# A change to a kernel

A Trainium2 kernel in raw Bass. Each change is traced through the code before it is run; then its result is given, and at the end why.

## The inputs

From the reference program:

~~~python
kernel_name = 'mk_hybrid_d1_jaxref_r8_07c625'
~~~

The reference program's inputs, by name, type and shape:

~~~text
L0_attn_a_x: float32 [16, 256, 128]
L0_attn_a_wq: float32 [128, 128]
L0_attn_a_wk: float32 [128, 128]
L0_attn_a_wv: float32 [128, 128]
L0_attn_b_w_q: float32 [16, 64, 128]
L0_attn_b_w_k: float32 [16, 64, 128]
L0_attn_b_w_v: float32 [16, 64, 128]
L0_attn_b_w_o: float32 [1024, 128]
L0_ffn_W1: float32 [8, 128, 512]
L0_ffn_b1: float32 [8, 512]
L0_ffn_W2: float32 [8, 512, 128]
L0_ffn_b2: float32 [8, 128]
L0_ffn_Wr: float32 [128, 8]
L0_ffn_br: float32 [8]
~~~

## The kernel

This version passes the check below. Parts that the changes do not touch are left out, as marked.

~~~python
from contextlib import ExitStack
import numpy as np
import concourse.bass as bass
from concourse import mybir
F32 = mybir.dt.float32
F32R = mybir.dt.float32r
BF16 = mybir.dt.bfloat16
I32 = mybir.dt.int32
ALU = mybir.AluOpType
ACT = mybir.ActivationFunctionType
AX = mybir.AxisListType
P = 128
NB, M, D = 16, 256, 128
TPB = M // P
NT = NB * TPB
H, DK = 16, 64
NPAIR = H // 2
E, F = 8, 512
FC = F // P
GROUPS = 2
GB = NB // GROUPS
GT = GB * TPB
NJ = GT + E - 1
NL = GROUPS * NJ
DI = D + 1
# ... lines 26 to 28 left out
RING = 4
EPS = 1e-5
SCALE_A = float(1.0 / np.sqrt(np.float32(D)))
# ... lines 32 to 35 left out
C_ID, C_UP, C_ONE = 0, P, 2 * P
# ... lines 37 to 40 left out
C_W = C_TILE + NJ * E
def one_pass(ap):
    return ap.bitcast(F32R)
def ds(i, n=1):
    return bass.ds(i, n)
def fixed(v):
    return isinstance(v, int)
def wait(eng, sem, value):
    if not fixed(value) or value > 0:
        eng.wait_ge(sem, value)
def turns(eng, body, first, last, n=2):
    assert first % n == 0 and last % n == 0
    with eng.Fori(first // n, last // n) as turn:
        for u in range(n):
            body(turn * n + u, u)
def peeled(body, first, last, n=2):
# ... lines 57 to 59 left out
S_BANKS, T_BANK, QK_BANK, OUT_BANK, V_BANK = (0, 1, 2, 3), 4, 5, 6, 7
ONCE_BANK = S_BANKS[1]
def expert_steps(eng, step, first=0, beside=None):
# ... lines 63 to 71 left out
def has(b, n=NB):
    return not fixed(b) or 0 <= b < n
def build(nc, ids, x, wqk_a, wv_a, rope, w_q, w_k, wv_b, w_o, W1, b1t, W2, b2, Wr, br, cst, out):
    ctx = ExitStack()
    with ctx:
        def sb(name, shape, dt=F32):
            return ctx.enter_context(nc.sbuf_tensor(name, shape, dt))
        def sem(name):
            return ctx.enter_context(nc.semaphore(name))
        xs_dram = [nc.dram_tensor(f"xs_dram{k}", [P * NJ, DI], F32, kind="Internal").ap() for k in range(4)]
        yt_dram = [nc.dram_tensor(f"yt_dram{k}", [NONE + P * NJ, D], F32, kind="Internal").ap() for k in range(4)]
        X = sb("X", [P, NT, D])
        CST = sb("CST", [P, C_W])
        ident = CST[:, C_ID:C_ID + P]
# ... lines 86 to 92 stand in the diff
        WVBh, WVBl = (sb(n, [P, H * DK]) for n in ("WVBh", "WVBl"))
        WO = sb("WO", [P, NPAIR, D])
        W1S = sb("W1S", [P, E, W1W])
# ... lines 96 to 98 left out
        LN = {}
        for n in "AFB":
            LN[n] = {
# ... lines 102 to 104 left out
                "s_stats": sem(f"ln{n}_stats"), "s_mv": sem(f"ln{n}_mv"), "s_var": sem(f"ln{n}_var"),
                "s_rstd": sem(f"ln{n}_rstd"), "s_out": sem(f"ln{n}_out"),
            }
        TOK = sb("TOK", [P, NT, DI])
        XY = sb("XY", [P, NL, DI])
        lent = XY[:, NJ:NL, :].rearrange("p j d -> p (j d)")
        xs1 = sb("xs1", [P, 2, D])
        w1b1 = sb("w1b1", [P, 2, W1W])
        xnT = sb("xnT", [P, 2, M])
        rot = w1b1[:, :, 0:2 * M]
# ... lines 115 to 120 stand in the diff
        xh, xl = (sb(n, [P, 2, M]) for n in ("xh", "xl"))
        nbb, rsb, rib = (sb(n, [P, 4, TPB]) for n in ("nbb", "rsb", "rib"))
        pb = sb("pb", [P, 4, 3 * P])
# ... lines 124 to 133 left out
        GATE = sb("GATE", [P, NT])
        IDS = sb("IDS", [P, NT + NJ], I32)
        POS = sb("POS", [P, NT], I32)
        TE = sb("TE", [P, NL], I32)
        r_mx = sb("r_mx", [P, GT])
        r_sh = sb("r_sh", [P, GT, E])
        r_ex = sb("r_ex", [P, GT, E])
        r_den = sb("r_den", [P, GT])
        r_eq = sb("r_eq", [P, GT, E])
        r_best = sb("r_best", [P, GT])
        r_ps = sb("r_ps", [P, 2 * E * GT])
        r_hot = sb("r_hot", [P, E, GT], BF16)
        r_inc = sb("r_inc", [P, E, GT])
        r_exc = sb("r_exc", [P, E, GT])
        r_cnt = sb("r_cnt", [P, E], I32)
        r_cnts = sb("r_cnts", [P, E], I32)
        r_nt = sb("r_nt", [P, E])
        r_cum = sb("r_cum", [P, E])
        r_base = sb("r_base", [P, E])
        r_pos = sb("r_pos", [P, GT])
        r_posi = sb("r_posi", [P, GT], I32)
        r_tile = sb("r_tile", [P, GT], I32)
        r_tilef = sb("r_tilef", [P, GT])
        r_cmp = sb("r_cmp", [P, NJ, E])
        r_te = sb("r_te", [P, NJ])
        xsT = pb[:, 3, 0:2 * P].rearrange("p (a t) -> p a t", a=2)
        PS = ctx.enter_context(nc.psum_tensor("PS", [P, 8, 512], F32))
        s_cst, s_x0, s_x1, s_wa, s_wb, s_wr, s_w1, s_w2, s_xs0 = (
            sem(n) for n in ("cst_in", "x_first_in", "x_rest_in", "w_attn_a_in", "w_attn_b_in", "w_router_in",
                             "w1_in", "w2_in", "xs_zeroed"))
        s_castb, s_zero = sem("consts_cast"), sem("zeros_set")
        (a_xT_ps, a_xT, a_qk_ps, a_qks, a_sin, a_rot, a_rope, a_v_ps, a_v, a_scores, a_max, a_nb, a_exp, a_rinv, a_pT_ps, a_pT,
         a_out_ps, a_x) = (sem("a_" + n) for n in (
# ... lines 167 to 172 stand in the diff
        last_gathered = [sem(f"last_gathered{q}") for q in range(4)]
        s_ids = sem("numbers_in")
        xs_in = [[sem(f"xs_in{k}_{c}") for c in range(len(XCHUNKS))] for k in range(4)]
        returned, lent_returned = [sem(f"returned{k}") for k in range(4)], sem("lent_returned")
        f_in, f_xT_ps, f_xT, f_w, f_h_ps, f_gelu, f_y_ps, f_y = (
            sem("f_" + n) for n in ("in", "xT_ps", "xT", "w", "h_ps", "gelu", "y_ps", "y"))
        b_wh, b_wl = (sem(n) for n in ("b_wh", "b_wl"))
        b_comb, b_xT_ps, b_xT, b_xl, b_v_ps, b_v, b_out_ps, b_x = (
            sem("b_" + n) for n in ("comb", "xT_ps", "xT", "xl", "v_ps", "v", "out_ps", "x"))
        b_qk_ps, b_qk, b_s_ps, b_nb, b_exp, b_rinv, b_p, b_pT_ps, b_pT, b_av, b_y = (
            sem("b_h" + n) for n in ("qk_ps", "qk", "s_ps", "nb", "exp", "rinv", "p", "pT_ps", "pT", "av", "y"))
        dve_waited, pool_waited = sem("dve_waited"), sem("pool_waited")
        x_done, s_out = sem("x_done"), sem("out_stored")
        block = ctx.enter_context(nc.Block())
        @block.sync
        def _(sp):
# ... lines 189 to 212 left out
            for k in range(4):
# ... lines 214 to 218 left out
                if k % 2 == 1:
                    for kk in (k - 1, k):
# ... lines 221 to 224 left out
                        t0 = GT * (kk % GROUPS)
# ... lines 226 to 235 left out
        def _(pool):
# ... lines 237 to 241 left out
            def rstd(ln, n, slot):
                pool.wait_ge(ln["s_var"], n + 1)
                nc.gpsimd.tensor_tensor(ln["rstd"][:, slot, :], ln["var"][:, slot, :], half[:, :],
                                        ALU.pow).then_inc(ln["s_rstd"], 1)
            def scatter(k, t):
                tile = GT * (k % GROUPS) + t
                nc.gpsimd.indirect_dma_start(
                    out=xs_dram[k], out_offset=bass.IndirectOffsetOnAxis(ap=POS[:, tile:tile + 1], axis=0),
                    in_=TOK[:, tile, :], in_offset=None).then_inc(scattered[k], 16)
            def before_scatters(k):
                pool.wait_ge(r_step, STEPS * (k + 1))
                pool.wait_ge(r_tok, GB * (k + 1))
                pool.wait_ge(s_xs0, 64)
            def give_back(k):
                for j in range(NJ):
                    if k == 1 and j == LENT:
                        attn_b(0, 0)
                    tile = NJ * (k % GROUPS) + j
                    pool.wait_ge(f_y, NJ * k + j + 1)
                    nc.gpsimd.indirect_dma_start(
                        out=yt_dram[k],
                        out_offset=bass.IndirectOffsetOnAxis(ap=XY[:, tile, D:DI].bitcast(I32), axis=0),
# ... lines 264 to 273 stand in the diff
                    wait(pool, a_rope, b)
                    if fixed(b) and b == 0:
# ... lines 276 to 287 stand in the diff
                scatter(1, t)
            def attn_b(s, u, more=None):
                hb, fb, gb, v = s - 1, s - 2, s - 3, (u + 1) % 2
                for q in range(QUADS):
                    b, t = (hb, q - 1) if q >= 1 else (fb, QUADS - 1)
                    for i in range(4):
                        if has(b):
# ... lines 295 to 298 left out
                            nc.gpsimd.tensor_scalar(pb[:, i, P:3 * P], pb[:, i, P:3 * P],
                                                    rib[:, i, 1:2], 1.0, ALU.mult, ALU.mult).then_inc(b_p, 1)
                        if more is not None:
                            more(4 * q + i)
                    if q == 0 and has(gb):
                        pool.wait_ge(LN["F"]["s_out"], gb + (NB + 1))
                        nc.gpsimd.tensor_copy(TOK[:, ds(TPB * gb, TPB), 0:D], LN["F"]["out"][:, v, :, :]).then_inc(r_tok, 1)
# ... lines 306 to 327 left out
        def _(act):
            def router_copy(n, slot, bank):
# ... lines 330 to 336 stand in the diff
                    act.wait_ge(a_xT_ps, b + 1)
                    wait(act, a_v_ps, b - 1)
# ... lines 339 to 346 stand in the diff
                    act.wait_ge(a_pT_ps, b + 1)
                    wait(act, a_out_ps, b - 1)
                    nc.scalar.copy(pTa[:, v, :, :], PS[:, 3, :].rearrange("p (t m) -> p t m", t=TPB)).then_inc(a_pT, 1)
                b = s - 1
# ... lines 351 to 357 stand in the diff
                    wait(act, a_pT_ps, b - 1)
                    wait(act, a_rinv, b - 1)
                    for i in range(TPB):
                        last = nc.scalar.activation(pa[:, u, i, :], PS[:, 2, i * M:(i + 1) * M], ACT.Exp,
                                                    bias=nba[:, u, i:i + 1], scale=SCALE_A,
# ... lines 363 to 365 left out
                if has(b):
                    act.wait_ge(a_v_ps, b + 1)
                    wait(act, a_out_ps, b - 1)
                    nc.scalar.copy(va[:, v, :, :], PS[:, 5, 0:TPB * D].rearrange("p (t d) -> p t d", t=TPB)).then_inc(a_v, 1)
            def route(k):
                act.wait_ge(r_step, STEPS * k + SHIFT_STEP)
                nc.scalar.activation(r_ex[:, :, :], r_sh[:, :, :], ACT.Exp).then_inc(r_exp, 1)
            def experts(layer):
# ... lines 374 to 376 left out
                def step(s, u):
                    w, v = u % 2, (u + 1) % 2
                    j = s - 2
                    if has(j, NL):
                        act.wait_ge(f_xT_ps, n0 + (j + 1))
                        wait(act, f_h_ps, ring(j))
                        nc.scalar.copy(xsT[:, w, :], PS[:, 2 + w, 0:P]).then_inc(f_xT, 1)
                    j = s - 3
                    if has(j, NL):
                        act.wait_ge(f_h_ps, n0 + (j + 1))
                        wait(act, f_y_ps, ring(j))
                        for c in range(FC):
                            last = nc.scalar.activation(hT[:, v, c, :], PS[:, v, c * P:(c + 1) * P], ACT.Gelu,
                                                        bias=w1b1[:, v, F + c:F + c + 1])
                        last.then_inc(f_gelu, 1)
# ... lines 392 to 400 left out
            def attn_b(s, u, q0=0, q1=QUADS):
                hb, fb, gb, v = s - 1, s - 2, s - 3, (u + 1) % 2
                def exp(b, hh):
# ... lines 404 to 407 left out
                    r, bank = hh % 4, S_BANKS[hh % 4]
                    nc.scalar.activation(pb[:, r, 0:P], PS[:, bank, 0:P], ACT.Exp, bias=nbb[:, r, 0:1],
                                         scale=-1.0, accum_out=rsb[:, r, 0:1])
                    nc.scalar.activation(pb[:, r, P:3 * P], PS[:, bank, P:3 * P], ACT.Exp,
                                         bias=nbb[:, r, 1:2], scale=-1.0,
# ... lines 413 to 422 left out
                for q in range(q0, q1):
# ... lines 424 to 436 left out
                    if q == 3 and has(s):
                        act.wait_ge(b_xT_ps, s + 1)
                        nc.scalar.copy(one_pass(xh[:, u, :]), PS[:, ONCE_BANK, 0:M]).then_inc(b_xT, 1)
# ... lines 440 to 446 left out
                    if has(bb):
                        y_copy(bb, pair, QK_BANK)
# ... lines 449 to 459 stand in the diff
            experts(0)
            peeled(attn_b, 1, 4)
            turns(act, attn_b, 4, 12)
            route(2)
            turns(act, attn_b, 12, 16)
# ... lines 465 to 467 left out
        def _(dve):
# ... lines 469 to 472 left out
            def bn_stats(ln, n, tile, slot):
                dve.sem_inc(dve_waited)
                for i in range(TPB):
                    last = nc.vector.bn_stats(ln["stats"][:, slot, i, :], X[:, ds(tile + i), :])
                last.then_inc(ln["s_stats"], 1)
            def bn_aggr(ln, n, slot):
                dve.wait_ge(ln["s_stats"], n + 1)
                dve.sem_inc(dve_waited)
                for i in range(TPB):
                    last = nc.vector.bn_aggr(ln["mv"][:, slot, i, :], ln["stats"][:, slot, i, :])
                last.then_inc(ln["s_mv"], 1)
            def norm_var(ln, n, slot):
                dve.wait_ge(ln["s_mv"], n + 1)
                nc.vector.tensor_scalar(ln["var"][:, slot, :], ln["mv"][:, slot, :, 1], EPS, None,
                                        ALU.add).then_inc(ln["s_var"], 1)
            def norm_stats(ln, n, tile, slot):
                bn_stats(ln, n, tile, slot)
                bn_aggr(ln, n, slot)
                norm_var(ln, n, slot)
            def norm_apply(ln, n, tile, slot):
                dve.wait_ge(ln["s_rstd"], n + 1)
                for i in range(TPB):
                    last = nc.vector.tensor_scalar(ln["out"][:, slot, i, :], X[:, ds(tile + i), :],
                                                   ln["mv"][:, slot, i, 0:1], ln["rstd"][:, slot, i:i + 1],
                                                   ALU.subtract, ALU.mult)
                last.then_inc(ln["s_out"], 1)
            def logits(n, tile, bank):
                dve.wait_ge(r_lg_ps, n + 1)
# ... lines 501 to 508 stand in the diff
                    dve.wait_ge(s_x1, 16)
                b = s - 4
                if has(b):
                    dve.wait_ge(a_out_ps, b + 1)
                    dve.wait_ge(a_rinv, b + 1)
                    for i in range(TPB):
                        last = nc.vector.scalar_tensor_tensor(
# ... lines 516 to 538 stand in the diff
                    if fixed(b) and b == 0:
# ... lines 540 to 553 stand in the diff
                    dve.wait_ge(a_sin, b + 1)
# ... lines 555 to 566 stand in the diff
                done = [STEPS * k]
# ... lines 568 to 626 stand in the diff
                def ring(j):
                    return n0 if fixed(j) and j < 2 else n0 + (j - 1)
                def step(s, u):
                    v, w, r = (u + 1) % 2, u % 2, u % RING
                    if has(s - 2, NL):
                        e = dve.value_load(TE[0:1, ds(s - 2)], min_val=0, max_val=E - 1)
                    j = s - 5
                    if has(j, NL):
                        n = n0 + j
                        dve.wait_ge(f_y_ps, n + 1)
                        nc.vector.tensor_tensor(XY[:, ds(j), 0:D], PS[:, 6 + v, 0:D],
                                                w2b2[:, (u - 5) % RING, FC * D:W2W], ALU.add).then_inc(f_y, 1)
                    j = s - 2
                    if has(j, NL):
                        n = n0 + j
                        if fixed(j) and j == 0 and layer == 0:
                            dve.wait_ge(s_w1, 32)
                            dve.wait_ge(s_w2, 16 * (FC + 1))
                        wait(dve, f_h_ps, ring(j))
                        wait(dve, f_gelu, ring(j))
                        nc.vector.tensor_copy(w1b1[:, w, :], W1S[:, ds(e), :])
                        wait(dve, f_y, n0 if fixed(j) and j < RING else n0 + (j - (RING - 1)))
                        nc.vector.tensor_copy(w2b2[:, (u - 2) % RING, :], W2S[:, ds(e), :]).then_inc(f_w, 1)
                    j = s
                    if has(j, NL):
                        for kk in range(GROUPS):
                            for c, (j0, _) in enumerate(XCHUNKS):
                                if fixed(j) and j == (kk * NJ if kk else j0):
# ... lines 655 to 661 stand in the diff
            def weight_parts(q):
                c = slice(q % 2 * 512, q % 2 * 512 + 512)
                dve.wait_ge(b_wh, q + 1)
                nc.vector.tensor_tensor(one_pass(WQKl[:, q // 2, c]), WQKB[:, q // 2, c], WQKh[:, q // 2, c],
                                        ALU.subtract).then_inc(b_wl, 1)
            def combine(tile, s_inc):
                for i in range(TPB):
                    last = nc.vector.scalar_tensor_tensor(
# ... lines 670 to 673 left out
            def attn_b(s, u, q0=0, q1=QUADS):
# ... lines 675 to 684 left out
                def reciprocal(b, hh):
                    cnt = b * H + hh
                    dve.wait_ge(b_exp, cnt + 1)
                    wait(dve, b_p, cnt - 3)
                    nc.vector.reciprocal(rib[:, hh % 4, :], rsb[:, hh % 4, :]).then_inc(b_rinv, 1)
# ... lines 690 to 693 left out
                for q in range(q0, q1):
# ... lines 695 to 728 left out
                    if q == 0 and has(gb):
                        dve.wait_ge(r_tok, gb + (NB - 1))
# ... lines 731 to 739 left out
                    if q == 3 and has(fb):
                        dve.wait_ge(b_x, fb + 1)
                        bn_stats(LN["F"], fb + NB, TPB * fb, u)
                        bn_aggr(LN["F"], fb + NB, u)
                        norm_var(LN["F"], fb + NB, u)
# ... lines 745 to 755 stand in the diff
            dve.wait_ge(b_wh, 5)
            nc.vector.tensor_tensor(one_pass(WVBl[:, :]), WVB, WVBh[:, :], ALU.subtract).then_inc(b_wl, 1)
            peeled(attn_b, 1, 4)
            turns(dve, attn_b, 4, 8)
            peeled(attn_b, 8, 12)
            route(2)
            turns(dve, attn_b, 12, 16)
            peeled(attn_b, 16, 19)
            experts(1)
            dve.wait_ge(gathered[2], 16)
            for q in range(8):
# ... lines 767 to 771 left out
        def _(pe):
            mm, tr = nc.tensor.matmul, nc.tensor.transpose
# ... lines 774 to 777 left out
            def router_T(n, slot, bank):
                pe.wait_ge(LN["F"]["s_out"], n + 1)
                for i in range(TPB):
                    last = tr(PS[:, bank, i * P:(i + 1) * P], LN["F"]["out"][:, slot, i, :], ident)
                last.then_inc(r_xT_ps, 1)
            def router(n, slot, bank):
                pe.wait_ge(r_xT, n + 1)
                for i in range(TPB):
# ... lines 786 to 792 stand in the diff
                    pe.wait_ge(LN["A"]["s_out"], b + 1)
                    wait(pe, a_xT, b)
                    for i in range(TPB):
                        last = tr(PS[:, 4, i * P:(i + 1) * P], LN["A"]["out"][:, v, i, :], ident)
                    last.then_inc(a_xT_ps, 1)
                b = s - 5
                if has(b):
                    if fixed(b) and b == 0:
                        pe.wait_ge(s_wr, 32)
# ... lines 802 to 813 left out
                if has(b):
                    if fixed(b) and b == 0:
                        pe.wait_ge(s_wa, 48)
# ... lines 817 to 826 stand in the diff
                    pe.wait_ge(a_rope, b + 1)
                    wait(pe, a_exp, b)
                    for i in range(TPB):
# ... lines 830 to 842 stand in the diff
                    pe.wait_ge(a_v, b + 1)
                    wait(pe, a_x, b)
                    for i in range(TPB):
                        for kc in range(TPB):
# ... lines 847 to 864 stand in the diff
                def ring(j):
                    return n0 if fixed(j) and j < 2 else n0 + (j - 1)
                def step(s, u):
                    v, w, r = (u + 1) % 2, u % 2, u % RING
                    j = s - 1
                    if has(j, NL):
                        n = n0 + j
                        pe.wait_ge(f_in, n + 1)
                        wait(pe, f_xT, ring(j))
                        tr(PS[:, 2 + v, 0:P], xs1[:, v, :], ident).then_inc(f_xT_ps, 1)
                    j = s - 3
                    if has(j, NL):
                        n = n0 + j
                        pe.wait_ge(f_xT, n + 1)
                        pe.wait_ge(f_w, n + 1)
                        wait(pe, f_gelu, ring(j))
                        for c in range(FC):
                            last = mm(PS[:, v, c * P:(c + 1) * P], w1b1[:, v, c * P:(c + 1) * P], xsT[:, v, :],
                                      start=True, stop=True)
                        last.then_inc(f_h_ps, 1)
                    j = s - 4
                    if has(j, NL):
                        n = n0 + j
                        pe.wait_ge(f_gelu, n + 1)
                        wait(pe, f_y, ring(j))
                        for c in range(FC):
                            last = mm(PS[:, 6 + w, 0:D], hT[:, w, c, :], w2b2[:, r, c * D:(c + 1) * D],
                                      start=c == 0, stop=c == FC - 1)
                        last.then_inc(f_y_ps, 1)
# ... lines 894 to 897 left out
            def attn_b(s, u, q0=0, q1=QUADS):
# ... lines 899 to 926 left out
                for q in range(q0, q1):
# ... lines 928 to 989 left out
                    if has(hb):
                        if q == 1 and has(gb):
                            pe.wait_ge(r_xT, gb + (NB + 1))
                        if q == 2 and has(gb):
                            pe.wait_ge(r_lg, gb + (NB + 1))
                        if q == 3 and has(s):
                            pe.wait_ge(b_xl, s + 1)
                        scores(n, 0)
                        scores(n, 1)
# ... lines 999 to 1009 stand in the diff
            peeled(attn_b, 1, 4)
            turns(pe, attn_b, 4, 12)
            route(2)
            turns(pe, attn_b, 12, 16)
            peeled(attn_b, 16, 19)
# ... lines 1015 to 1021 stand in the diff
def tables():
    i = np.arange(D // 2, dtype=np.float32)
    theta = np.power(np.float32(10000.0), (np.float32(-2.0) * (i - np.float32(1.0)) / np.float32(D)).astype(np.float32))
    ang = (np.arange(M, dtype=np.float32)[:, None] * theta[None, :].astype(np.float32)).astype(np.float32)
    cos, sin = np.cos(ang).T, np.sin(ang).T
    rope = np.zeros((P, 2, 2, M), np.float32)
# ... lines 1028 to 1037 left out
    cst[:, C_SCAN:C_SCAN + E * GT] = (np.arange(E * GT) % GT != 0)
    cst[:, C_TILE:C_TILE + NJ * E] = np.arange(NJ * E) // E
    return rope.reshape(P, 2, 2 * M), cst
def kernel(**inputs):
# ... lines 1042 to 1048 stand in the diff
                          NONE + np.arange(P * NJ).reshape(P, NJ)], axis=1).astype(np.int32)
# ... lines 1050 to 1058 stand in the diff
        "w_o": a["attn_b_w_o"],
        "W1": a["ffn_W1"],
        "b1t": a["ffn_b1"].reshape(E, FC, P).transpose(2, 0, 1),
# ... lines 1062 to 1075 left out
~~~

## The check

Each version is built for the chip and then run in the instruction-level simulator with its race detector on. The run must end, and the outputs must be finite and agree with the reference within bounds. A version can fail by a data race, a semaphore race, a deadlock, NaN or inf, wrong values, a read of memory that it has not written, or a refusal by the build. The simulator fills memory that was never written with NaN and refuses most reads of bytes that still belong to an earlier tile.

## Change 1, to the kernel above

~~~diff
--- before.py
+++ after.py
@@ -86,7 +86,7 @@
         upperb = sb("upperb", [P, P], BF16)
         onesb = sb("onesb", [P, P], BF16)
         half = sb("half", [P, TPB])
-        WQK = sb("WQK", [P, 4, D])
+        WQK = sb("WQK", [P, 2, D])
         WVA = sb("WVA", [P, D])
         ROPE = sb("ROPE", [P, 2, 2 * M])
         WQKh, WQKl = (sb(n, [P, 2, H * DK]) for n in ("WQKh", "WQKl"))
@@ -115,6 +115,7 @@
         qks = lent[:, 4 * TPB * M:4 * TPB * M + 2 * M]
         qk = sb("qk", [P, 2, 2, M])
         va = sb("va", [P, 2, TPB, D])
+        nbF = sb("nbF", [P, 2, TPB])
         mxa, nba, rsa, ria = (sb(n, [P, 2, TPB]) for n in ("mxa", "nba", "rsa", "ria"))
         pa = lent[:, 0:2 * TPB * M].rearrange("p (a b m) -> p a b m", a=2, b=TPB)
         pTa = lent[:, 2 * TPB * M:4 * TPB * M].rearrange("p (a b m) -> p a b m", a=2, b=TPB)
@@ -167,6 +168,7 @@
              "xT_ps", "xT", "qk_ps", "qks", "sin", "rot", "rope", "v_ps", "v", "scores", "max", "nb", "exp", "rinv", "pT_ps", "pT",
              "out_ps", "x"))
         r_xT_ps, r_xT, r_tok, r_lg_ps, r_lg = (sem("r_" + n) for n in ("xT_ps", "xT", "tok", "lg_ps", "lg"))
+        s_nbF = sem("lnF_shift")
         r_step, r_exp, r_pre_ps = (sem("r_" + n) for n in ("step", "exp", "pre_ps"))
         scattered = [sem(f"scattered{k}") for k in range(4)]
         gathered = [sem(f"gathered{k}") for k in range(4)]
@@ -264,10 +266,10 @@
                         in_=XY[:, tile, 0:D], in_offset=None).then_inc(
                             lent_returned if k == 1 and j < LENT else returned[k], 16)
             def attn_a(s, u):
+                if has(s - 4):
+                    rstd(LN["F"], s - 4, u)
                 if has(s):
                     rstd(LN["A"], s, u)
-                if has(s - 4):
-                    rstd(LN["F"], s - 4, u)
                 b = s - 1
                 if has(b):
                     pool.wait_ge(a_qks, b + 1)
@@ -276,12 +278,14 @@
                         pool.wait_ge(s_wa, 48)
                     nc.gpsimd.tensor_tensor(rot[:, 1, :], qks[:, :], ROPE[:, 1, :], ALU.mult).then_inc(a_sin, 1)
             peeled(attn_a, 0, 8)
-            turns(pool, attn_a, 8, 14)
-            for s in range(14, NB + 5):
+            turns(pool, attn_a, 8, ROUTE0_AT - 1)
+            attn_a(ROUTE0_AT - 1, 0)
+            for s in range(ROUTE0_AT, NB + 5):
                 attn_a(s, s % 2)
-                if s == 14:
+                if s == ROUTE0_AT + 2:
                     before_scatters(0)
-                for t in range(3 * (s - 14), min(3 * (s - 13), GT)):
+                t0 = sum(SCATTERS_A[:s - ROUTE0_AT])
+                for t in range(t0, t0 + SCATTERS_A[s - ROUTE0_AT]):
                     scatter(0, t)
             before_scatters(1)
             for t in range(GT):
@@ -330,7 +334,7 @@
                 act.wait_ge(r_xT_ps, n + 1)
                 wait(act, r_lg_ps, n - 1)
                 nc.scalar.copy(fT[:, slot, :], PS[:, bank, 0:M]).then_inc(r_xT, 1)
-            def attn_a(s, u):
+            def attn_a(s, u, beside=None):
                 v = (u + 1) % 2
                 b = s - 1
                 if has(b):
@@ -339,8 +343,6 @@
                     nc.scalar.copy(xnT[:, v, :], PS[:, 4, 0:M]).then_inc(a_xT, 1)
                 b = s - 5
                 if has(b):
-                    act.wait_ge(LN["F"]["s_out"], b + 1)
-                    nc.scalar.copy(TOK[:, ds(TPB * b, TPB), 0:D], LN["F"]["out"][:, v, :, :]).then_inc(r_tok, 1)
                     router_copy(b, v, 7)
                 b = s - 3
                 if has(b):
@@ -351,7 +353,23 @@
                 if has(b):
                     act.wait_ge(a_qk_ps, b + 1)
                     wait(act, a_sin, b)
-                    nc.scalar.copy(qks[:, :], PS[:, 1, :]).then_inc(a_qks, 1)
+                    h = P // 2
+                    nc.scalar.copy(qks[0:h, :], PS[h:P, 0, :])
+                    nc.scalar.copy(qks[h:P, :], PS[0:h, 0, :]).then_inc(a_qks, 1)
+                if beside is not None:
+                    beside()
+                b = s - 4
+                if has(b):
+                    act.wait_ge(s_nbF, b + 1)
+                    wait(act, r_xT_ps, b - 1)
+                    for i in range(TPB):
+                        last = nc.scalar.activation(LN["F"]["out"][:, u, i, :], X[:, ds(TPB * b + i), :], ACT.Identity,
+                                                    bias=nbF[:, u, i:i + 1], scale=LN["F"]["rstd"][:, u, i:i + 1])
+                    last.then_inc(LN["F"]["s_out"], 1)
+                b = s - 5
+                if has(b):
+                    act.wait_ge(LN["F"]["s_out"], b + 1)
+                    nc.scalar.copy(TOK[:, ds(TPB * b, TPB), 0:D], LN["F"]["out"][:, v, :, :]).then_inc(r_tok, 1)
                 b = s - 2
                 if has(b):
                     act.wait_ge(a_nb, b + 1)
@@ -449,11 +467,9 @@
                     if has(b):
                         y_copy(b, 2 * t, T_BANK)
             peeled(attn_a, 0, 8)
-            turns(act, attn_a, 8, 14)
-            route(0)
-            turns(act, attn_a, 14, 16)
-            for s in range(16, NB + 5):
-                attn_a(s, s % 2)
+            turns(act, attn_a, 8, ROUTE0_AT - 1)
+            for s in range(ROUTE0_AT - 1, NB + 5):
+                attn_a(s, s % 2, (lambda: route(0)) if s == ROUTE0_AT else None)
                 if s >= NB + 1:
                     weight_parts(s - (NB + 1))
             nc.scalar.copy(one_pass(WVBh[:, :]), WVB).then_inc(b_wh, 1)
@@ -501,8 +517,11 @@
                 nc.vector.tensor_tensor(LG[:, ds(tile, TPB), :],
                                         PS[:, bank, M:M + TPB * E].rearrange("p (t e) -> p t e", t=TPB),
                                         BRS[:, None, :].to_broadcast([P, TPB, E]), ALU.add).then_inc(r_lg, 1)
-            def attn_a(s, u):
+            def attn_a(s, u, parts=()):
                 v = (u + 1) % 2
+                def part():
+                    for _ in parts:
+                        return
                 if fixed(s) and s == 0:
                     dve.wait_ge(s_x0, 16)
                 if fixed(s) and s == 2:
@@ -516,23 +535,30 @@
                             out=X[:, ds(TPB * b + i), :], in0=PS[:, 6, i * D:(i + 1) * D], scalar=ria[:, u, i:i + 1],
                             in1=X[:, ds(TPB * b + i), :], op0=ALU.mult, op1=ALU.add)
                     last.then_inc(a_x, 1)
-                if has(s):
-                    if not fixed(s) or s >= 2:
-                        dve.wait_ge(a_xT_ps, s - 1)
-                    norm_stats(LN["A"], s, TPB * s, u)
-                if has(b):
-                    dve.wait_ge(a_x, b + 1)
-                    wait(dve, r_tok, b - 1)
-                    norm_stats(LN["F"], b, TPB * b, u)
                 b = s - 3
                 if has(b):
                     dve.wait_ge(a_exp, b + 1)
                     nc.vector.reciprocal(ria[:, v, :], rsa[:, v, :]).then_inc(a_rinv, 1)
+                f = s - 4
                 if has(s):
-                    norm_apply(LN["A"], s, TPB * s, u)
-                b = s - 4
-                if has(b):
-                    norm_apply(LN["F"], b, TPB * b, u)
+                    bn_stats(LN["A"], s, TPB * s, u)
+                if has(f):
+                    dve.wait_ge(a_x, f + 1)
+                    bn_stats(LN["F"], f, TPB * f, u)
+                part()
+                if has(f):
+                    bn_aggr(LN["F"], f, u)
+                part()
+                if has(s):
+                    bn_aggr(LN["A"], s, u)
+                part()
+                if has(f):
+                    wait(dve, LN["F"]["s_out"], f - 1)
+                    norm_var(LN["F"], f, u)
+                part()
+                if has(s):
+                    norm_var(LN["A"], s, u)
+                part()
                 b = s - 1
                 if has(b):
                     dve.wait_ge(a_qk_ps, b + 1)
@@ -540,14 +566,35 @@
                         dve.wait_ge(s_wa, 48)
                     wait(dve, a_rope, b)
                     nc.vector.tensor_tensor(rot[:, 0, :], PS[:, 0, :], ROPE[:, 0, :], ALU.mult).then_inc(a_rot, 1)
+                part()
+                if has(f):
+                    dve.wait_ge(LN["F"]["s_rstd"], f + 1)
+                    nc.vector.scalar_tensor_tensor(out=nbF[:, u, :], in0=LN["F"]["mv"][:, u, :, 0], scalar=-1.0,
+                                                   in1=LN["F"]["rstd"][:, u, :], op0=ALU.mult,
+                                                   op1=ALU.mult).then_inc(s_nbF, 1)
+                part()
                 b = s - 2
                 if has(b):
                     dve.wait_ge(a_scores, b + 1)
                     wait(dve, a_exp, b - 1)
                     nc.vector.reduce_max(mxa[:, u, :], PS[:, 2, :].rearrange("p (t m) -> p t m", t=TPB),
                                          AX.X).then_inc(a_max, 1)
+                part()
+                b = s - 5
+                if has(b):
+                    if fixed(b) and b == 0:
+                        dve.wait_ge(s_wr, 32)
+                    logits(b, TPB * b, 7)
+                b = s - 2
+                if has(b):
                     dve.wait_ge(a_max, b + 1)
                     nc.vector.tensor_scalar(nba[:, u, :], mxa[:, u, :], -SCALE_A, None, ALU.mult).then_inc(a_nb, 1)
+                part()
+                if has(s):
+                    if not fixed(s) or s >= 2:
+                        dve.wait_ge(a_xT_ps, s - 1)
+                    norm_apply(LN["A"], s, TPB * s, u)
+                part()
                 b = s - 1
                 if has(b):
                     dve.wait_ge(a_rot, b + 1)
@@ -555,12 +602,8 @@
                     wait(dve, a_scores, b - 1)
                     nc.vector.tensor_tensor(qk[:, v, :, :].rearrange("p a m -> p (a m)"), rot[:, 0, :], rot[:, 1, :],
                                             ALU.add).then_inc(a_rope, 1)
-                b = s - 5
-                if has(b):
-                    if fixed(b) and b == 0:
-                        dve.wait_ge(s_wr, 32)
-                    logits(b, TPB * b, 7)
-            def route(k, between=None):
+                part()
+            def route(k):
                 g = k % GROUPS
                 t0 = g * GT
                 lg = LG[:, t0:t0 + GT, :]
@@ -568,59 +611,57 @@
                 def then(ins):
                     done[0] += 1
                     ins.then_inc(r_step, 1)
-                    if between is not None and done[0] % PACE == 0:
-                        n = done[0] % STEPS // PACE
-                        between((n if n else PACED) - 1)
+                    yield
                     dve.wait_ge(r_step, done[0])
                 def over_e(ap):
                     return ap.unsqueeze(2).to_broadcast([P, GT, E])
                 dve.wait_ge(r_lg, GB * (k + 1))
-                then(nc.vector.reduce_max(r_mx[:, :], lg, AX.X))
-                then(nc.vector.tensor_tensor(r_sh[:, :, :], lg, over_e(r_mx[:, :]), ALU.subtract))
-                then(nc.vector.tensor_tensor(r_eq[:, :, :], lg, over_e(r_mx[:, :]), ALU.is_equal))
+                yield from then(nc.vector.reduce_max(r_mx[:, :], lg, AX.X))
+                yield from then(nc.vector.tensor_tensor(r_sh[:, :, :], lg, over_e(r_mx[:, :]), ALU.subtract))
+                yield from then(nc.vector.tensor_tensor(r_eq[:, :, :], lg, over_e(r_mx[:, :]), ALU.is_equal))
                 e8 = CST[:, C_E8:C_E8 + E]
-                then(nc.vector.tensor_tensor(r_eq[:, :, :], r_eq[:, :, :], e8[:, None, :].to_broadcast([P, GT, E]),
+                yield from then(nc.vector.tensor_tensor(r_eq[:, :, :], r_eq[:, :, :], e8[:, None, :].to_broadcast([P, GT, E]),
                                              ALU.mult))
-                then(nc.vector.reduce_max(r_best[:, :], r_eq[:, :, :], AX.X))
-                then(nc.vector.tensor_tensor(r_hot[:, :, :].rearrange("p e t -> p t e"),
+                yield from then(nc.vector.reduce_max(r_best[:, :], r_eq[:, :, :], AX.X))
+                yield from then(nc.vector.tensor_tensor(r_hot[:, :, :].rearrange("p e t -> p t e"),
                                              e8[:, None, :].to_broadcast([P, GT, E]), over_e(r_best[:, :]),
                                              ALU.is_equal))
                 dve.wait_ge(r_exp, k + 1)
-                then(nc.vector.reduce_sum(r_den[:, :], r_ex[:, :, :], AX.X))
-                then(nc.vector.reciprocal(GATE[:, t0:t0 + GT], r_den[:, :]))
+                yield from then(nc.vector.reduce_sum(r_den[:, :], r_ex[:, :, :], AX.X))
+                yield from then(nc.vector.reciprocal(GATE[:, t0:t0 + GT], r_den[:, :]))
                 dve.wait_ge(r_pre_ps, k + 1)
-                then(nc.vector.tensor_copy(r_ps[:, :], PS[:, ROUTE_BANKS[k], 0:2 * E * GT]))
+                yield from then(nc.vector.tensor_copy(r_ps[:, :], PS[:, ROUTE_PLACES[k][0], ROUTE_PLACES[k][1]:ROUTE_PLACES[k][1] + 2 * E * GT]))
                 assert done[0] == STEPS * k + READ_STEP
                 pre = r_ps[:, 0:E * GT].rearrange("p (e t) -> p e t", e=E)
                 tot = r_ps[:, E * GT:2 * E * GT]
-                then(nc.vector.tensor_tensor_scan(r_inc[:, :, :].rearrange("p e t -> p (e t)"),
+                yield from then(nc.vector.tensor_tensor_scan(r_inc[:, :, :].rearrange("p e t -> p (e t)"),
                                                   CST[:, C_SCAN:C_SCAN + E * GT], tot, 0.0, ALU.mult, ALU.add))
-                then(nc.vector.tensor_tensor(r_exc[:, :, :].rearrange("p e t -> p (e t)"),
+                yield from then(nc.vector.tensor_tensor(r_exc[:, :, :].rearrange("p e t -> p (e t)"),
                                              r_inc[:, :, :].rearrange("p e t -> p (e t)"), tot, ALU.subtract))
-                then(nc.vector.tensor_scalar(r_cnt[:, :], r_inc[:, :, GT - 1], float(P - 1), None, ALU.add))
-                then(nc.vector.tensor_scalar(r_cnts[:, :], r_cnt[:, :], 7, None, ALU.logical_shift_right))
-                then(nc.vector.tensor_copy(r_nt[:, :], r_cnts[:, :]))
-                then(nc.vector.tensor_tensor_scan(r_cum[:, :], CST[:, C_ONE:C_ONE + E], r_nt[:, :], 0.0,
+                yield from then(nc.vector.tensor_scalar(r_cnt[:, :], r_inc[:, :, GT - 1], float(P - 1), None, ALU.add))
+                yield from then(nc.vector.tensor_scalar(r_cnts[:, :], r_cnt[:, :], 7, None, ALU.logical_shift_right))
+                yield from then(nc.vector.tensor_copy(r_nt[:, :], r_cnts[:, :]))
+                yield from then(nc.vector.tensor_tensor_scan(r_cum[:, :], CST[:, C_ONE:C_ONE + E], r_nt[:, :], 0.0,
                                                   ALU.mult, ALU.add))
-                then(nc.vector.tensor_tensor(r_base[:, :], r_cum[:, :], r_nt[:, :], ALU.subtract))
-                then(nc.vector.scalar_tensor_tensor(
+                yield from then(nc.vector.tensor_tensor(r_base[:, :], r_cum[:, :], r_nt[:, :], ALU.subtract))
+                yield from then(nc.vector.scalar_tensor_tensor(
                     out=r_exc[:, :, :], in0=r_base[:, :].unsqueeze(2).to_broadcast([P, E, GT]), scalar=float(P),
                     in1=r_exc[:, :, :], op0=ALU.mult, op1=ALU.add))
-                then(nc.vector.tensor_tensor(r_exc[:, :, :], pre, r_exc[:, :, :], ALU.add))
-                then(nc.vector.tensor_tensor(r_exc[:, :, :], r_exc[:, :, :], r_hot[:, :, :], ALU.mult))
-                then(nc.vector.reduce_sum(r_pos[:, :], r_exc[:, :, :].rearrange("p e t -> p t e"), AX.X))
-                then(nc.vector.tensor_copy(r_posi[:, :], r_pos[:, :]))
-                then(nc.vector.tensor_scalar(r_tile[:, :], r_posi[:, :], 7, None, ALU.logical_shift_right))
-                then(nc.vector.tensor_copy(r_tilef[:, :], r_tile[:, :]))
-                then(nc.vector.tensor_scalar(r_pos[:, :], r_pos[:, :], float(NJ), None, ALU.mult))
-                then(nc.vector.scalar_tensor_tensor(out=POS[:, t0:t0 + GT], in0=r_tilef[:, :],
+                yield from then(nc.vector.tensor_tensor(r_exc[:, :, :], pre, r_exc[:, :, :], ALU.add))
+                yield from then(nc.vector.tensor_tensor(r_exc[:, :, :], r_exc[:, :, :], r_hot[:, :, :], ALU.mult))
+                yield from then(nc.vector.reduce_sum(r_pos[:, :], r_exc[:, :, :].rearrange("p e t -> p t e"), AX.X))
+                yield from then(nc.vector.tensor_copy(r_posi[:, :], r_pos[:, :]))
+                yield from then(nc.vector.tensor_scalar(r_tile[:, :], r_posi[:, :], 7, None, ALU.logical_shift_right))
+                yield from then(nc.vector.tensor_copy(r_tilef[:, :], r_tile[:, :]))
+                yield from then(nc.vector.tensor_scalar(r_pos[:, :], r_pos[:, :], float(NJ), None, ALU.mult))
+                yield from then(nc.vector.scalar_tensor_tensor(out=POS[:, t0:t0 + GT], in0=r_tilef[:, :],
                                                     scalar=float(1 - NJ * P), in1=r_pos[:, :], op0=ALU.mult,
                                                     op1=ALU.add))
-                then(nc.vector.tensor_tensor(
+                yield from then(nc.vector.tensor_tensor(
                     r_cmp[:, :, :], CST[:, C_TILE:C_TILE + NJ * E].rearrange("p (j e) -> p j e", e=E),
                     r_cum[:, None, :].to_broadcast([P, NJ, E]), ALU.is_ge))
-                then(nc.vector.reduce_sum(r_te[:, :], r_cmp[:, :, :], AX.X))
-                then(nc.vector.tensor_scalar(TE[:, g * NJ:(g + 1) * NJ], r_te[:, :], float(E - 1), None, ALU.min))
+                yield from then(nc.vector.reduce_sum(r_te[:, :], r_cmp[:, :, :], AX.X))
+                yield from then(nc.vector.tensor_scalar(TE[:, g * NJ:(g + 1) * NJ], r_te[:, :], float(E - 1), None, ALU.min))
                 assert done[0] == STEPS * (k + 1), done[0]
             def experts(layer):
                 n0 = NL * layer
@@ -655,7 +696,9 @@
                                     dve.wait_ge(xs_in[GROUPS * layer + kk][c], 16)
                         wait(dve, f_xT_ps, ring(j))
                         nc.vector.tensor_copy(xs1[:, w, :], XY[:, ds(j), 0:D]).then_inc(f_in, 1)
-                route(GROUPS * layer + 1, lambda i: step(i, i % RING))
+                for i, _ in enumerate(route(GROUPS * layer + 1), 1):
+                    if i % PACE == 0:
+                        step(i // PACE - 1, (i // PACE - 1) % RING)
                 expert_steps(dve, step, PACED, first_quarter if layer == 0 else None)
             def first_quarter(i):
                 attn_b(0, 0, i, i + 1)
@@ -745,11 +788,13 @@
                     if has(b):
                         reciprocal(b, 4 * t + 3)
             peeled(attn_a, 0, 8)
-            turns(dve, attn_a, 8, 14)
-            route(0)
-            turns(dve, attn_a, 14, 16)
-            for s in range(16, NB + 5):
-                attn_a(s, s % 2)
+            turns(dve, attn_a, 8, ROUTE0_AT - 1)
+            parts = route(0)
+            for s in range(ROUTE0_AT - 1, NB + 5):
+                attn_a(s, s % 2, parts if s >= ROUTE0_AT else ())
+                if s == ROUTE0_AT + 2:
+                    for _ in parts:
+                        pass
                 if s >= NB + 1:
                     weight_parts(s - (NB + 1))
             experts(0)
@@ -786,7 +831,7 @@
                     last = mm(PS[:, bank, M + i * E:M + (i + 1) * E], fT[:, slot, i * P:(i + 1) * P], WRS[:, :],
                               start=True, stop=True)
                 last.then_inc(r_lg_ps, 1)
-            def attn_a(s, u):
+            def attn_a(s, u, beside=None):
                 v = (u + 1) % 2
                 b = s - 1
                 if has(b):
@@ -817,10 +862,8 @@
                     pe.wait_ge(a_xT, b + 1)
                     wait(pe, a_rot, b)
                     wait(pe, a_qks, b)
-                    for i in range(2):
-                        for w in range(2):
-                            last = mm(PS[:, i, w * M:(w + 1) * M], WQK[:, 2 * w + i, :], xnT[:, v, :],
-                                      start=True, stop=True)
+                    for w in range(2):
+                        last = mm(PS[:, 0, w * M:(w + 1) * M], WQK[:, w, :], xnT[:, v, :], start=True, stop=True)
                     last.then_inc(a_qk_ps, 1)
                 b = s - 2
                 if has(b):
@@ -830,13 +873,11 @@
                         last = mm(PS[:, 2, i * M:(i + 1) * M], qk[:, u, 0, i * P:(i + 1) * P], qk[:, u, 1, :],
                                   start=True, stop=True)
                     last.then_inc(a_scores, 1)
-                b = s - 1
-                if has(b):
-                    wait(pe, a_v, b)
-                    for i in range(TPB):
-                        last = mm(PS[:, 5, i * D:(i + 1) * D], xnT[:, v, i * P:(i + 1) * P], WVA[:, :],
-                                  start=True, stop=True)
-                    last.then_inc(a_v_ps, 1)
+                b = s - 5
+                if has(b):
+                    router(b, v, 7)
+                if beside is not None:
+                    beside()
                 b = s - 3
                 if has(b):
                     pe.wait_ge(a_pT, b + 1)
@@ -847,18 +888,23 @@
                             last = mm(PS[:, 6, i * D:(i + 1) * D], pTa[:, v, kc, i * P:(i + 1) * P],
                                       va[:, v, kc, :], start=kc == 0, stop=kc == TPB - 1)
                     last.then_inc(a_out_ps, 1)
-                b = s - 5
-                if has(b):
-                    router(b, v, 7)
+                b = s - 1
+                if has(b):
+                    wait(pe, a_v, b)
+                    for i in range(TPB):
+                        last = mm(PS[:, 5, i * D:(i + 1) * D], xnT[:, v, i * P:(i + 1) * P], WVA[:, :],
+                                  start=True, stop=True)
+                    last.then_inc(a_v_ps, 1)
             def route(k):
-                bank = ROUTE_BANKS[k]
+                bank, c0 = ROUTE_PLACES[k]
                 pe.wait_ge(r_step, STEPS * k + HOT_STEP)
                 if k == 2:
                     pe.wait_ge(b_v, ROUTE2_AT * QUADS)
                 hot = r_hot[:, :, :].rearrange("p e t -> p (e t)")
-                mm(PS[:, bank, 0:E * GT], upperb[:, :], hot, start=True, stop=True)
-                mm(PS[:, bank, E * GT:2 * E * GT], onesb[:, :], hot, start=True, stop=True).then_inc(r_pre_ps, 1)
-                if k % GROUPS == 0:
+                mm(PS[:, bank, c0:c0 + E * GT], upperb[:, :], hot, start=True, stop=True)
+                mm(PS[:, bank, c0 + E * GT:c0 + 2 * E * GT], onesb[:, :], hot, start=True,
+                   stop=True).then_inc(r_pre_ps, 1)
+                if k == 2:
                     pe.wait_ge(r_step, STEPS * k + READ_STEP)
             def experts(layer):
                 n0 = NL * layer
@@ -999,11 +1045,9 @@
             pe.wait_ge(s_cst, 16)
             pe.wait_ge(s_castb, 1)
             peeled(attn_a, 0, 8)
-            turns(pe, attn_a, 8, 14)
-            route(0)
-            turns(pe, attn_a, 14, 16)
-            for s in range(16, NB + 5):
-                attn_a(s, s % 2)
+            turns(pe, attn_a, 8, ROUTE0_AT - 1)
+            for s in range(ROUTE0_AT - 1, NB + 5):
+                attn_a(s, s % 2, (lambda: route(0)) if s == ROUTE0_AT else None)
             experts(0)
             pe.wait_ge(f_y, 2 * NJ)
             pe.wait_ge(b_wl, 5)
@@ -1015,7 +1059,9 @@
             experts(1)
 STEPS, SHIFT_STEP, HOT_STEP, READ_STEP = 28, 2, 6, 9
 ROUTE2_AT = 11
-ROUTE_BANKS = (7, 5, 7, 5)
+ROUTE0_AT = 13
+SCATTERS_A = (0, 0, 2, 2, 3, 3, 3, 3)
+ROUTE_PLACES = ((4, M), (5, 0), (7, 0), (5, 0))
 PACE = 4
 PACED = STEPS // PACE
 _OUT = (NB, M, D)
@@ -1042,7 +1088,7 @@
     import concourse.bacc as _bacc
     from concourse.bass_utils import run_bass_kernel_spmd as _run
     a = {n.replace("L0_", ""): np.asarray(v) for n, v in inputs.items()}
-    swap = np.arange(D) ^ 1
+    order = np.concatenate([np.arange(0, D, 2), np.arange(1, D, 2)])
     wq, wk = a["attn_a_wq"].T, a["attn_a_wk"].T
     rope, cst = tables()
     ids = np.concatenate([np.arange(NT)[None, :] % GT * P + np.arange(P)[:, None],
@@ -1050,9 +1096,9 @@
     arrays = {
         "ids": ids,
         "x": a["attn_a_x"],
-        "wqk_a": np.stack([wq, wq[:, swap], wk, wk[:, swap]], axis=1),
+        "wqk_a": np.stack([wq[:, order], wk[:, order]], axis=1),
         "wv_a": a["attn_a_wv"].T,
-        "rope": rope,
+        "rope": rope[order],
         "w_q": a["attn_b_w_q"].reshape(H * DK, D).T,
         "w_k": a["attn_b_w_k"].reshape(H * DK, D).T,
         "wv_b": a["attn_b_w_v"].reshape(H * DK, D).T,
~~~

### Trace

1. Hunks in order.
   - `WQK` shrinks to `[P, 2, D]`.
   - New SBUF `nbF`, new semaphore `s_nbF`.
   - Pool: `rstd` F before A; scatters rescheduled by `ROUTE0_AT` and `SCATTERS_A`.
   - ACT `attn_a`: `beside`; `qks` filled by two half-partition copies from bank 0; the F normalisation and the `TOK` copy move here; new driver loop.
   - DVE `attn_a`: reordered, `parts`/`part()`, `nbF` computed, `norm_apply` for F removed.
   - DVE `route`: `between` removed, `then` yields, every step becomes `yield from`, read place from `ROUTE_PLACES`.
   - DVE `experts`: drives `route` through `enumerate`. DVE driver: `parts = route(0)`.
   - PE: two QK matmuls in bank 0, V and router moved, `route` writes at `c0`, the READ_STEP wait kept for k == 2 only; new driver.
   - Constants, and host arrays reordered by `order`.

2. Rope permutation. `order` puts even dims in rows 0..63 and odd dims in 64..127, so new row r (dim 2r) has its partner at row r+64. `qks[0:h]` takes `PS[h:P, 0]` and `qks[h:P]` takes `PS[0:h, 0]`: exactly the swap. `rope[order]` permutes the table equally, and the q·k sum does not depend on row order. V still uses `WVA` on unpermuted `xnT`. The values agree. The load of `WQK` is left out.

3. Bank 0. Does PE overwrite it early? It waits `a_rot` ≥ b and `a_qks` ≥ b, which covers both readers of b-1. Between the readers, ACT waits `a_qk_ps` ≥ b+1 and DVE waits `a_qk_ps` ≥ b+1 and `a_rope` ≥ b; nothing orders ACT's read against DVE's `rot` read. The bytes are only read, so no data is at stake by address, yet the Trainium skill's PSUM page says that reads by two engines in one bank and quadrant collide. This stays open as a possible B, depending on whether the detector counts two reads.

4. F normalisation. `nbF` = -mean·rstd, and ACT's Identity gives x·rstd - mean·rstd, which is right. `X` is ready: DVE waited `a_x` ≥ f+1 before `bn_stats`, and ACT waits `s_nbF` ≥ b+1. Reuse of slot u: DVE waits `s_out` ≥ f-1 before `norm_var`, so ACT has finished f-2 before Pool rewrites `rstd` and DVE rewrites `nbF`. The output slot is guarded against PE by `wait(act, r_xT_ps, b - 1)`. The `TOK` copy one step later waits `s_out` ≥ b+1. The operands are legal: `[P, 1]` fp32 bias and scale from SBUF.

5. Circular waits within `attn_a`, at s = 13. DVE emits `norm_var` F, then A; Pool takes F, then A; DVE's `rot` needs `a_qk_ps` ≥ 13, which needs ACT's `xnT` copy and the `a_rot`, `a_qks` counts of the previous step. ACT then enters route(0), needing `r_step` ≥ 2, before its F apply; PE needs `r_step` ≥ 6. DVE has six `part()` calls up to just after `rot`, so steps 1..6 issue. Step 7 needs `r_exp` ≥ 1, available after ACT's step-2 wait. No cycle here.

6. route(0) amounts. There are 11 `part()` calls per `attn_a`: s = 13 emits 1..11, s = 14 emits 12..22, s = 15 emits 23..28 and then finishes. `for _ in parts: return` advances one yield and does not close the generator, since the name still holds it. Pool's `before_scatters(0)` at s = 15 needs `r_step` ≥ 28, which DVE reaches. `SCATTERS_A` has 8 entries for s = 13..20 and sums to 16 = GT.

7. route(0) place: bank 4, columns 256..511 (2·8·16 = 256 wide). PE's next transposes into bank 4 (b = 13) wait A `s_out` ≥ 14, and DVE's `norm_apply` A for 13 is queued behind step 9, the PSUM read emitted at the ninth part. PE's write at s = 13 follows its wait for `a_xT` ≥ 13. The dropped READ_STEP wait is covered.

8. V and out moves. PE's V(s-1) now follows out(s-3); ACT's `va` write waits `a_v_ps` ≥ b+1 and `a_out_ps` ≥ b-1, both issued by PE in steps up to the same s. ACT's `xnT` reuse waits `a_v_ps` ≥ b-1. These hold.

9. Generator callers. A Python function containing `yield from` runs nothing when called; it only returns a generator. Which calls of DVE's `route` are driven?
   - k = 0: `parts = route(0)`, drained at s = ROUTE0_AT + 2.
   - k = 1 and 3: `for i, _ in enumerate(route(GROUPS * layer + 1), 1)`. i = 4..28 gives steps 0..6, as before.
   - k = 2: the DVE driver, outside every hunk, still reads `peeled(attn_b, 8, 12)`, `route(2)`, `turns(dve, attn_b, 12, 16)`.
   The last is a bare call. Its result is discarded, so none of the 28 instructions, increments or waits of DVE's route(2) is emitted.

10. Does anyone need them? `r_step` is incremented only in `then`. After k = 0 and k = 1 it stands at 56.
    - ACT, between `turns(act, attn_b, 4, 12)` and `turns(act, attn_b, 12, 16)`, calls its plain `route(2)`: `act.wait_ge(r_step, 28*2 + 2)` = 58.
    - PE calls its plain `route(2)` at the same place: `pe.wait_ge(r_step, 28*2 + 6)` = 62, then 56 + 9 = 65.
    The ACT and PE versions contain no `yield`, so their waits are emitted.

11. Can DVE get to route(3), whose increments might lift the count past 58? DVE continues in `attn_b` for s = 12 and later, where `reciprocal` does `dve.wait_ge(b_exp, cnt + 1)`. Those exps come from ACT's `attn_b` at s = 12, behind ACT's wait for 58; scores come from PE, behind its wait for 62. DVE's route(3) lies in `experts(1)`, after `peeled(attn_b, 16, 19)`. So DVE waits on ACT/PE, while ACT and PE wait on increments never reached. Even the route asserts do not catch it, as the body never runs.

12. Weighing. The stop at `r_step` = 56 is certain on every schedule and is independent of left-out lines. The bank 0 double read comes earlier in time but is a fault only if two reads are flagged; no byte is written there. The space change is tiny, with `WQK` shrinking. The expected outcome is a deadlock in layer-two attention around s = 12, with ACT waiting for 58 and PE for 62.

Verdict before the run: it deadlocks (chance of passing: 3 in 100).

### Result

The version failed with a data race.

~~~text
PsumBankConflict: PSUM bank conflict (core 0): DVE READ(PS) and the earlier Activation READ(PS) both use PSUM bank 0, partitions 0-31, and nothing orders them: the earlier instruction is Activation instruction #3 and engine DVE is only synchronized with Activation instructions through #1.
Prior Instruction I-1638 : ACT TensorCopy out=[dt.float32@XY_set+384791:[[5934, 64], [1, 512]]] in=[dt.float32@PS_set:[[4096, 64], [1, 512]]]  update:S[a_qks]++1
Current Instruction I-4016 : DVE TensorTensor wait:S[w_attn_a_in]>=48 out=[dt.float32@w1b1_set:[[1032, 128], [1, 512]]] in=[dt.float32@PS_set:[[4096, 128], [1, 512]], dt.float32@ROPE_set:[[1024, 128], [1, 512]]] op=AluOpType.mult  update:S[a_rot]++1
~~~

## Trying a fix

Step 3 found it: ACT's second `qks` copy (Activation #3) and DVE's `rot` product both read bank 0, partitions 0-31; DVE is ordered only through #1. The product needs `a_qks`. Steps 9 to 11's undrained DVE `route(2)` is mended too.

~~~diff
--- before.py
+++ after.py
@@ -566,4 +566,5 @@
                         dve.wait_ge(s_wa, 48)
                     wait(dve, a_rope, b)
+                    dve.wait_ge(a_qks, b + 1)
                     nc.vector.tensor_tensor(rot[:, 0, :], PS[:, 0, :], ROPE[:, 0, :], ALU.mult).then_inc(a_rot, 1)
                 part()
@@ -804,5 +805,6 @@
             turns(dve, attn_b, 4, 8)
             peeled(attn_b, 8, 12)
-            route(2)
+            for _ in route(2):
+                pass
             turns(dve, attn_b, 12, 16)
             peeled(attn_b, 16, 19)
~~~

Waiting for `a_qks` ≥ b + 1 puts both half copies before the DVE read. ACT reaches them using only DVE work of earlier steps, and at s = 13 they precede ACT's route(0), so no cycle should form. Draining route(2) emits its 28 increments, lifting `r_step` from 56 to 84, past 58, 62 and 65. The remaining risk is another bank or semaphore ordering fault in the moved work, or in left-out lines. Chance of passing: 84 in 100.

The patched version passed the check.

The run confirms the wait and the driven `route(2)` together, in the simulator and not on a chip; neither hunk was tested alone. The wait cures the conflict and adds only an order between the two reads, which bank 0 needs in one direction or the other. ACT waiting for `a_rot` before its copies is another place. The forecast's "only DVE work of earlier steps" rests partly on left-out PE waits.

## Why change 1 failed

The rule is bank by quadrant: the Trainium skill's PSUM page says that two engines may not access one PSUM bank and 32-partition quadrant together, reads against reads included.

In the kernel before the change ACT read `PS[:, 1, :]` and DVE read `PS[:, 0, :]`, so separate banks protected the same waits.

`route(2)` falls under a second rule: calling a generator function runs none of its body until something iterates it.

On a chip. A chip would be harmed: the PSUM page reports a ScalarE read beside a VectorE read raising `PSUM_COLLISION`, with mostly wrong data when they overlap.

The trace in hindsight. Step 3 found the pair and quoted the collision rule, then left it open "depending on whether the detector counts two reads". Step 12 demoted it to "a fault only if two reads are flagged". It leaned on a checker that might look only at bytes, although the PSUM page counts reads against reads as a collision.

Step 12 noted rightly that the double read comes earlier in time, yet it ranked the deadlock above it. The two reads are already unordered at s = 1 of `attn_a`. The undriven `route(2)` comes only after `peeled(attn_b, 8, 12)` in layer two, so the conflict is met first.

Steps 9 to 11 stand as reasoning, but no run reached that deadlock: the first stopped earlier, and the patched version drives the generator. Its pass agrees with steps 6 and 7, on the 11 parts per `attn_a`, the scatter sum of 16 and the place in bank 4. It also agrees with step 2: the permuted layout gives the right values.

To carry over. When a change merges two PSUM banks into one, list every access to the merged bank and require an order, direct or through other waits, between any two on different engines that share a quadrant, even if both only read. When two faults are found, rank them by the trip in which each is first met.
